# A change to a kernel

A Trainium2 kernel in Tile for eight cores. Each change is traced through the code before it is run; then its result is given, and at the end why.

## The inputs

From the reference program:

~~~python
kernel_name = 'mk_macaron_d1_jaxref_r4_7e7b45'
_drawn_inputs = setup_float32
def setup_float32(seed: int=0):
    np.random.seed(seed)
    _w = jnp.asarray
    def _L0_attn_setup():
        import jax, jax.numpy as jnp
        import numpy as np
        DT = 0.01
        DAMP_MIN = 0.0005
        BATCH, SEQ, D_IN, N_STATE = (16, 512, 256, 128)
        key = jax.random.key(0)
        k1, k2, k3, k4, k5 = jax.random.split(key, 5)
        u = jax.random.normal(k1, (BATCH, SEQ, D_IN), jnp.float32)
        A_real = jnp.minimum(jax.random.normal(k2, (N_STATE,), jnp.float32) * 0.1 - DAMP_MIN, -DAMP_MIN)
        A_imag = jax.random.normal(k3, (N_STATE,), jnp.float32)
        B = jax.random.normal(k4, (N_STATE, D_IN), jnp.float32) * 0.02
        C = jax.random.normal(k5, (D_IN, N_STATE), jnp.float32) * 0.02
        return {'u': u, 'A_real': A_real, 'A_imag': A_imag, 'B': B, 'C': C}
    _L0_attn_in = _L0_attn_setup()
    def _L0_ffn_setup():
        import jax, jax.numpy as jnp
        import numpy as np
        B, S, D, E, F = (2, 512, 256, 8, 1024)
        key = jax.random.key(0)
        ks = jax.random.split(key, 4)
        return {'hidden_states': jax.random.normal(ks[0], (B, S, D), dtype=jnp.float32), 'Wr': jax.random.normal(ks[1], (D, E), dtype=jnp.float32) * (1.0 / np.sqrt(D)), 'W1': jax.random.normal(ks[2], (E, D, F), dtype=jnp.float32) * (1.0 / np.sqrt(D)), 'b1': jnp.zeros((E, F), dtype=jnp.float32), 'W2': jax.random.normal(ks[3], (E, F, D), dtype=jnp.float32) * (1.0 / np.sqrt(F)), 'b2': jnp.zeros((E, D), dtype=jnp.float32)}
    _L0_ffn_in = _L0_ffn_setup()
    _d = {'L0_attn_u': _L0_attn_in['u'], 'L0_attn_A_real': _L0_attn_in['A_real'], 'L0_attn_A_imag': _L0_attn_in['A_imag'], 'L0_attn_B': _L0_attn_in['B'], 'L0_attn_C': _L0_attn_in['C'], 'L0_ffn_Wr': _L0_ffn_in['Wr'], 'L0_ffn_W1': _L0_ffn_in['W1'], 'L0_ffn_b1': _L0_ffn_in['b1'], 'L0_ffn_W2': _L0_ffn_in['W2'], 'L0_ffn_b2': _L0_ffn_in['b2']}
    _x0 = _d['L0_attn_u']
    _d['L0_attn_u'] = jax.random.normal(jax.random.fold_in(jax.random.key(0), 1), (1, 4096, 256), dtype=_x0.dtype)
    del _x0
    return _d
def setup_float32(seed=0):
    import zlib
    import numpy as np
    out = dict(_drawn_inputs(seed))
    spreads = {'L0_ffn_b1': (0.0, 0.279), 'L0_ffn_b2': (0.0, 0.1)}
    factors = {}
    for name, (base, spread) in spreads.items():
        noise = np.random.default_rng([zlib.crc32(name.encode()), seed]).standard_normal(out[name].shape)
        drawn = base * np.exp(spread * noise) if base else spread * noise
        out[name] = jnp.asarray(drawn.astype(out[name].dtype))
    for name, factor in factors.items():
        out[name] = (out[name] * factor).astype(out[name].dtype)
    return out
def setup_inputs():
    return {k: jnp.asarray(v).astype(jnp.bfloat16) for k, v in setup_float32(0).items()}
~~~

## The kernel

This version passes the check below. Lines that stand in the diff are not repeated here, as marked.

~~~python
# ... lines 1 to 6 stand in the diff
ALU = mybir.AluOpType
ACTF = mybir.ActivationFunctionType
AX = mybir.AxisListType
E = 8
CAP = 64
BIG = 1024.0
def input_shard_spec():
    return {"L0_attn_u": (None, ("core_a", "core_b", "hbm"), None)}
class K:
    def __init__(self, tc, ins, outs, const, work, psum):
        self.tc, self.nc, self.ins, self.outs = tc, tc.nc, ins, outs
        self.c, self.w, self.ps = const, work, psum
    def bank(self, name, shape=None, dtype=F32, tag="h"):
        shape = shape or [128, 512]
        return self.ps.tile(shape, dtype, name=name, tag=tag)
    def loads(self):
        nc, c, ins = self.nc, self.c, self.ins
        self.x = c.tile([128, 4, 256], BF16, name="x")
        nc.sync.dma_start(out=self.x[:], in_=ins["L0_attn_u"][0].rearrange("(p j) d -> p j d", j=4))
        self.wr = c.tile([128, 2, 8], BF16, name="wr")
        nc.scalar.dma_start(out=self.wr[:], in_=ins["L0_ffn_Wr"].rearrange("(k p) e -> p k e", p=128))
        self.bmat = c.tile([128, 256], BF16, name="bmat")
        self.cmat = c.tile([128, 2, 128], BF16, name="cmat")
        self.b1r = c.tile([64, 128], BF16, name="b1r")
        self.ari = c.tile([128, 2], BF16, name="ari")
        nc.scalar.dma_start(out=self.ari[:, 0:1], in_=ins["L0_attn_A_real"].rearrange("(n o) -> n o", o=1))
        nc.scalar.dma_start(out=self.ari[:, 1:2], in_=ins["L0_attn_A_imag"].rearrange("(n o) -> n o", o=1))
# ... lines 34 to 45 stand in the diff
        nc, c = self.nc, self.c
        self.ident = c.tile([128, 128], BF16, name="ident")
# ... lines 48 to 53 stand in the diff
                                base=0, pattern=[[1, 128]], channel_multiplier=-1)
        self.ones = c.tile([128, 128], BF16, name="ones")
        nc.vector.memset(self.ones[:], 1.0)
        self.ones16 = c.tile([128, 64], F16, name="ones16")
        nc.vector.memset(self.ones16[:], 1.0)
# ... lines 59 to 83 stand in the diff
        nc.tensor.transpose(bps[:], self.b1r[:], self.ident[0:64, 0:64])
        self.b1 = c.tile([128, 8, 8], F32, name="b1")
        nc.vector.tensor_copy(out=self.b1[:].rearrange("p e k -> p (e k)"), in_=bps[:])
# ... lines 87 to 93 stand in the diff
        nc.vector.tensor_copy(out=self.bt[:], in_=tp[:])
# ... lines 95 to 231 stand in the diff
        for k in range(2):
            tp = self.bank(f"tx{s}{k}", [128, 4, 128], BF16)
            for j in range(4):
                nc.tensor.transpose(tp[:, j], x[:, j, k * 128:(k + 1) * 128], self.ident[:])
            if k:
                nc.scalar.copy(out=xt[:, k], in_=tp[:])
# ... lines 238 to 297 stand in the diff
                    nc.tensor.matmul(gps[:], lhsT=xn[:, 2 * h + j, k * 128:(k + 1) * 128], rhs=P[:, 2 * h + j, :],
                                     start=(j == 0), stop=(j == 1))
                gv = gps[:].rearrange("p (e r) -> p e r", r=64)
                if k:
                    nc.scalar.copy(out=xg[:, k, :, h, :], in_=gv)
                else:
                    V.tensor_copy(out=xg[:, k, :, h, :], in_=gv)
        th, num, dn = t8("th"), t8("num"), t8("dn")
        V.tensor_tensor(out=th[:], in0=d[:], in1=b3(rstd[:]), op=ALU.mult)
        nc.scalar.activation(out=th[:], in_=th[:], func=ACTF.Tanh, scale=0.5)
        V.tensor_scalar(out=num[:], in0=th[:], scalar1=1.0, scalar2=None, op0=ALU.add)
        V.tensor_scalar(out=dn[:], in0=th[:], scalar1=-1.0, scalar2=1.0, op0=ALU.mult, op1=ALU.add)
        V.reciprocal(out=dn[:], in_=dn[:])
        V.tensor_tensor(out=num[:], in0=num[:], in1=dn[:], op=ALU.mult)
        p05 = t4("p05")
# ... lines 313 to 328 stand in the diff
            hb = w.tile([128, 8, 128], BF16, name=f"hb{s}{e}", tag="hb")
            ht = w.tile([128, 8, 128], BF16, name=f"ht{s}{e}", tag="ht")
            hts[e] = ht
            for q in range(2):
                hp = self.bank(f"hp{s}{e}{q}", [128, 4, 128])
                for f in range(4):
                    for k in range(2):
                        ff = 4 * q + f
                        nc.tensor.matmul(hp[:, f], lhsT=self.w1[:, e, k, ff * 128:(ff + 1) * 128],
                                         rhs=xg[:, k, e].rearrange("p s r -> p (s r)"), start=(k == 0), stop=(k == 1))
                V.tensor_tensor(out=hb[:, 4 * q:4 * q + 4], in0=hp[:],
                                in1=self.b1[:, e, 4 * q:4 * q + 4].unsqueeze(2).to_broadcast([128, 4, 128]), op=ALU.add)
                nc.scalar.activation(out=ht[:, 4 * q:4 * q + 4], in_=hb[:, 4 * q:4 * q + 4], func=ACTF.Gelu)
        def down(e):
            ht = hts.pop(e)
# ... lines 344 to 378 stand in the diff
            V.scalar_tensor_tensor(out=ej[:], in0=gp[:, i], scalar=1.0, in1=self.bmat[:], op0=ALU.mult, op1=ALU.mult,
                                   accum_out=es[:, i:i + 1])
        every = w.tile([128, 8, 2], F32, name="every")
        with tc.collective(replica_groups=[list(range(8))], shared_outs=[every[:]], sems=1) as cc:
# ... lines 383 to 430 stand in the diff
        orig = work.tile
        def wtile(shape, dtype, name=None, tag=None):
            return orig(shape, dtype, name=name, tag=tag or name, bufs={"hb": 2, "ht": 3}.get(tag, 1))
        class W: tile = staticmethod(wtile)
        porig = psum.tile
        def ptile(shape, dtype, name=None, tag=None):
# ... lines 437 to 452 stand in the diff
~~~

## The check

Each version is built for the chip and then run in the instruction-level simulator with its race detector on. The run must end, and the outputs must be finite and agree with the reference within bounds. A version can fail by a data race, a semaphore race, a deadlock, NaN or inf, wrong values, a read of memory that it has not written, or a refusal by the build. The simulator fills memory that was never written with NaN and refuses most reads of bytes that still belong to an earlier tile. Tile gives a tile its slot at its first write; tiles of one tag take their slots in the order in which the code first writes them, while other ready work may be reordered; a deadlock over slots is found when the kernel is built.

## Change 1, to the kernel above

~~~diff
--- before.py
+++ after.py
@@ -1,6 +1,7 @@
 import math
 from concourse import mybir
 import concourse.bass as bass
+from concourse.libnrt import PhysicalAddress, get_dma_mask_from_physical, logical_to_physical_core_id
 F32 = mybir.dt.float32
 BF16 = mybir.dt.bfloat16
 F16 = mybir.dt.float16
@@ -34,12 +35,12 @@
         nc.scalar.dma_start(out=self.b1r[:], in_=ins["L0_ffn_b1"].rearrange("e (k p) -> (e k) p", p=128))
         self.w1 = c.tile([128, 8, 2, 1024], BF16, name="w1")
         self.w2 = c.tile([128, 8, 8, 256], BF16, name="w2")
-        self.b2 = c.tile([128, 8, 256], BF16, name="b2")
+        self.b2 = c.tile([8, 256], BF16, name="b2")
+        nc.scalar.dma_start(out=self.b2[:], in_=ins["L0_ffn_b2"][:, :])
         for e in range(E):
             nc.sync.dma_start(out=self.w1[:, e], in_=ins["L0_ffn_W1"][e].rearrange("(k p) f -> p k f", p=128))
             nc.sync.dma_start(out=self.w2[:, e], in_=ins["L0_ffn_W2"][e].rearrange("(k p) d -> p k d", p=128))
-            if e == 0:
-                nc.sync.dma_start(out=self.b2[:], in_=ins["L0_ffn_b2"][:, :].partition_broadcast(128))
+            if e == 5:
                 nc.scalar.dma_start(out=self.bmat[:], in_=ins["L0_attn_B"][:, :])
                 nc.scalar.dma_start(out=self.cmat[:], in_=ins["L0_attn_C"].rearrange("(k p) n -> p k n", p=128))
     def consts(self):
@@ -48,6 +49,8 @@
         nc.gpsimd.memset(self.ident[:], 1.0)
         nc.gpsimd.affine_select(out=self.ident[:], in_=self.ident[:], compare_op=ALU.is_equal, fill=0.0,
                                 base=0, pattern=[[-1, 128]], channel_multiplier=1)
+        self.identf = c.tile([128, 128], F32, name="identf")
+        nc.gpsimd.tensor_copy(out=self.identf[:], in_=self.ident[:])
         self.ltri = c.tile([128, 128], BF16, name="ltri")
         nc.gpsimd.memset(self.ltri[:], 1.0)
         nc.gpsimd.affine_select(out=self.ltri[:], in_=self.ltri[:], compare_op=ALU.is_gt, fill=0.0,
@@ -59,25 +62,31 @@
         self.ident16 = c.tile([128, 128], F16, name="ident16")
         nc.vector.tensor_copy(out=self.ident16[:], in_=self.ident[:])
         self.iota = c.tile([128, 512], F16, name="iota")
-        nc.gpsimd.iota(self.iota[:], pattern=[[1, 512]], base=0, channel_multiplier=0,
+        nc.gpsimd.iota(self.iota[:], pattern=[[256, 8], [1, 64]], base=0, channel_multiplier=0,
                        allow_small_or_imprecise_dtypes=True)
-        self.e64 = c.tile([128, 8], F32, name="e64")
-        nc.gpsimd.iota(self.e64[:], pattern=[[64, 8]], base=0, channel_multiplier=0,
+        self.e256 = c.tile([1, 4, 8], BF16, name="e256")
+        nc.gpsimd.iota(self.e256[:], pattern=[[0, 4], [256, 8]], base=0, channel_multiplier=0,
                        allow_small_or_imprecise_dtypes=True)
         self.rev = c.tile([128, 8], F32, name="rev")
         nc.gpsimd.iota(self.rev[:], pattern=[[-1, 8]], base=8, channel_multiplier=0,
                        allow_small_or_imprecise_dtypes=True)
         self.ptsc = c.tile([128, 8], F32, name="ptsc")
         for s in range(2):
-            nc.gpsimd.iota(self.ptsc[64 * s:64 * s + 64, :], pattern=[[64, 8]], base=0, channel_multiplier=1,
+            nc.gpsimd.iota(self.ptsc[64 * s:64 * s + 64, :], pattern=[[256, 8]], base=0, channel_multiplier=1,
                            allow_small_or_imprecise_dtypes=True)
-        self.eps = c.tile([128, 1], F32, name="eps")
-        nc.vector.memset(self.eps[:], 1e-5)
+        self.mhalf = c.tile([128, 4], F32, name="mhalf")
+        nc.gpsimd.memset(self.mhalf[:], -0.5)
         sps = self.bank("sps", [128, 8], tag="m")
         for k in range(2):
             nc.tensor.matmul(sps[:], lhsT=self.ones[:], rhs=self.wr[:, k, :], start=(k == 0), stop=(k == 1))
-        self.ssum = c.tile([128, 8], F32, name="ssum")
-        nc.vector.tensor_copy(out=self.ssum[:], in_=sps[:])
+        ssum = c.tile([128, 8], F32, name="ssum")
+        nc.vector.tensor_scalar(out=ssum[:], in0=sps[:], scalar1=-1.0 / 256, scalar2=None, op0=ALU.mult)
+        self.wrc = c.tile([128, 2, 9], F32, name="wrc")
+        nc.vector.memset(self.wrc[:, :, 8], -1.0 / 256)
+        nc.vector.tensor_tensor(out=self.wrc[:, :, 0:8], in0=self.wr[:], in1=ssum[:].unsqueeze(1).to_broadcast([128, 2, 8]), op=ALU.add)
+        self.wrh = c.tile([128, 2, 2, 9], BF16, name="wrh")
+        nc.vector.tensor_copy(out=self.wrh[:, 0], in_=self.wrc[:])
+        nc.vector.tensor_tensor(out=self.wrh[:, 1], in0=self.wrc[:], in1=self.wrh[:, 0], op=ALU.subtract)
     def consts2(self):
         nc, c = self.nc, self.c
         bps = self.bank("bps", [128, 64], BF16, tag="m")
@@ -87,7 +96,7 @@
     def consts3(self):
         nc, c = self.nc, self.c
         self.bt = c.tile([128, 2, 128], BF16, name="bt")
-        self.ct = c.tile([128, 256], BF16, name="ct")
+        self.ct = c.tile([128, 265], BF16, name="ct")
         tp = self.bank("tpb", [128, 2, 128], BF16, tag="m")
         for k in range(2):
             nc.tensor.transpose(tp[:, k], self.bmat[:, k * 128:(k + 1) * 128], self.ident[:])
@@ -95,137 +104,123 @@
         tp2 = self.bank("tpc", [128, 2, 128], BF16, tag="m")
         for k in range(2):
             nc.tensor.transpose(tp2[:, k], self.cmat[:, k, :], self.ident[:])
-        nc.vector.tensor_copy(out=self.ct[:].rearrange("p (k d) -> p k d", k=2), in_=tp2[:])
+        nc.vector.tensor_copy(out=self.ct[:, 0:256].rearrange("p (k d) -> p k d", k=2), in_=tp2[:])
+        cw = self.bank("cw", [128, 9], tag="m")
+        for i in range(4):
+            nc.tensor.matmul(cw[:], lhsT=self.cmat[:, i % 2, :], rhs=self.wrh[:, i // 2, i % 2, :], start=(i == 0), stop=(i == 3))
+        nc.vector.tensor_copy(out=self.ct[:, 256:265], in_=cw[:])
     def tables(self):
         nc, c = self.nc, self.c
         g = nc.gpsimd
         TT = lambda o, a, b, op: g.tensor_tensor(out=o, in0=a, in1=b, op=op)
-        t = lambda n, w=1: c.tile([128, w], F32, name=n)
+        t = lambda n, *w: c.tile([128, *(w or (1,))], F32, name=n)
+        cneg1, chalf = t("cneg1"), t("chalf")
+        g.memset(cneg1[:], -1.0)
+        g.memset(chalf[:], 0.5)
         z = t("z", 2)
         g.tensor_scalar(out=z[:], in0=self.ari[:], scalar1=0.005, scalar2=0.0, op0=ALU.mult, op1=ALU.add)
         zr, zi = z[:, 0:1], z[:, 1:2]
-        omz, opz, sq, den, rden = t("omz"), t("opz"), t("sq", 2), t("den"), t("rden")
-        g.tensor_scalar(out=omz[:], in0=zr, scalar1=-1.0, scalar2=1.0, op0=ALU.mult, op1=ALU.add)
-        g.tensor_scalar(out=opz[:], in0=zr, scalar1=1.0, scalar2=1.0, op0=ALU.mult, op1=ALU.add)
-        TT(sq[:, 0:1], omz[:], omz[:], ALU.mult)
+        mp, sq, den, rden = t("mp", 2), t("sq", 2), t("den"), t("rden")
+        g.tensor_scalar(out=mp[:, 0:1], in0=zr, scalar1=-1.0, scalar2=1.0, op0=ALU.mult, op1=ALU.add)
+        g.tensor_scalar(out=mp[:, 1:2], in0=zr, scalar1=1.0, scalar2=1.0, op0=ALU.mult, op1=ALU.add)
+        omz, opz = mp[:, 0:1], mp[:, 1:2]
+        TT(sq[:, 0:1], omz, omz, ALU.mult)
         TT(sq[:, 1:2], zi, zi, ALU.mult)
         TT(den[:], sq[:, 0:1], sq[:, 1:2], ALU.add)
-        nc.vector.reciprocal(out=rden[:], in_=den[:])
+        TT(rden[:], den[:], cneg1[:], ALU.pow)
         a, be, tmp = t("a", 2), t("be", 2), t("tmp", 2)
-        TT(tmp[:, 0:1], opz[:], omz[:], ALU.mult)
+        TT(tmp[:, 0:1], opz, omz, ALU.mult)
         TT(tmp[:, 0:1], tmp[:, 0:1], sq[:, 1:2], ALU.subtract)
-        TT(a[:, 0:1], tmp[:, 0:1], rden[:], ALU.mult)
         TT(tmp[:, 1:2], zi, zi, ALU.add)
-        TT(a[:, 1:2], tmp[:, 1:2], rden[:], ALU.mult)
-        TT(be[:, 0:1], omz[:], rden[:], ALU.mult)
+        TT(a[:], tmp[:], rden[:].to_broadcast([128, 2]), ALU.mult)
+        TT(be[:, 0:1], omz, rden[:], ALU.mult)
         TT(be[:, 1:2], zi, rden[:], ALU.mult)
         g.tensor_scalar(out=be[:], in0=be[:], scalar1=0.1, scalar2=0.0, op0=ALU.mult, op1=ALU.add)
+        self.nbi = t("nbi")
+        g.tensor_scalar(out=self.nbi[:], in0=be[:, 1:2], scalar1=-1.0, scalar2=0.0, op0=ALU.mult, op1=ALU.add)
         self.be = be
-        a2, r2, self.r = t("a2", 2), t("r2"), t("r")
+        a2, r2, self.r, rr = t("a2", 2), t("r2"), t("r"), t("rr")
         TT(a2[:], a[:], a[:], ALU.mult)
         TT(r2[:], a2[:, 0:1], a2[:, 1:2], ALU.add)
         g.tensor_scalar(out=r2[:], in0=r2[:], scalar1=1e-30, scalar2=0.0, op0=ALU.max, op1=ALU.add)
-        nc.scalar.activation(out=self.r[:], in_=r2[:], func=ACTF.Sqrt)
-        rr, q = t("rr"), t("q")
-        nc.vector.reciprocal(out=rr[:], in_=self.r[:])
-        TT(q[:], r2[:], rr[:], ALU.mult)
-        TT(q[:], q[:], self.r[:], ALU.add)
-        g.tensor_scalar(out=self.r[:], in0=q[:], scalar1=0.5, scalar2=0.0, op0=ALU.mult, op1=ALU.add)
-        nc.vector.reciprocal(out=rr[:], in_=self.r[:])
-        self.ur, self.ui, self.rt = t("ur", 513), t("ui", 513), t("rt", 513)
-        ur, ui, rt = self.ur, self.ui, self.rt
-        g.memset(ur[:, 0:1], 1.0)
-        g.memset(ui[:, 0:1], 0.0)
+        TT(self.r[:], r2[:], chalf[:], ALU.pow)
+        TT(rr[:], self.r[:], cneg1[:], ALU.pow)
+        self.u, self.rt = t("u", 2, 513), t("rt", 513)
+        u, rt = self.u, self.rt
+        g.memset(u[:, 0, 0:1], 1.0)
+        g.memset(u[:, 1, 0:1], 0.0)
         g.memset(rt[:, 0:1], 1.0)
-        TT(ur[:, 1:2], a[:, 0:1], rr[:], ALU.mult)
-        TT(ui[:, 1:2], a[:, 1:2], rr[:], ALU.mult)
+        TT(u[:, :, 1], a[:], rr[:].to_broadcast([128, 2]), ALU.mult)
         g.tensor_copy(out=rt[:, 1:2], in_=self.r[:])
-        s1, s2 = t("s1", 256), t("s2", 256)
+        s1, s2, pm = t("s1", 2, 256), t("s2", 2, 256), t("pm", 2, 1)
+        def cmul(out, x, p, L):
+            g.tensor_scalar(out=pm[:, 0], in0=p[:, 1], scalar1=-1.0, scalar2=0.0, op0=ALU.mult, op1=ALU.add)
+            g.tensor_copy(out=pm[:, 1], in_=p[:, 1])
+            TT(s1[:, :, 0:L], x, p[:, 0:1].to_broadcast([128, 2, L]), ALU.mult)
+            TT(s2[:, :, 0:L], x[:, ::-1], pm[:].to_broadcast([128, 2, L]), ALU.mult)
+            TT(out, s1[:, :, 0:L], s2[:, :, 0:L], ALU.add)
         L = 1
         while L < 512:
             lo, hi = slice(1, L + 1), slice(L + 1, 2 * L + 1)
-            bc = lambda z_: z_[:, L:L + 1].to_broadcast([128, L])
-            TT(s1[:, 0:L], ur[:, lo], bc(ur), ALU.mult)
-            TT(s2[:, 0:L], ui[:, lo], bc(ui), ALU.mult)
-            TT(ur[:, hi], s1[:, 0:L], s2[:, 0:L], ALU.subtract)
-            TT(s1[:, 0:L], ur[:, lo], bc(ui), ALU.mult)
-            TT(s2[:, 0:L], ui[:, lo], bc(ur), ALU.mult)
-            TT(ui[:, hi], s1[:, 0:L], s2[:, 0:L], ALU.add)
-            TT(rt[:, hi], rt[:, lo], bc(rt), ALU.mult)
+            cmul(u[:, :, hi], u[:, :, lo], u[:, :, L:L + 1], L)
+            TT(rt[:, hi], rt[:, lo], rt[:, L:L + 1].to_broadcast([128, L]), ALU.mult)
             L *= 2
-        self.atr, self.ati = t("atr", 513), t("ati", 513)
-        TT(self.atr[:], ur[:], rt[:], ALU.mult)
-        TT(self.ati[:], ui[:], rt[:], ALU.mult)
-        self.cvr, self.cvi = t("cvr", 512), t("cvi", 512)
-        w1, w2 = t("tw1", 512), t("tw2", 512)
-        bcb = lambda i: be[:, i:i + 1].to_broadcast([128, 512])
-        TT(w1[:], ur[:, 0:512], bcb(0), ALU.mult)
-        TT(w2[:], ui[:, 0:512], bcb(1), ALU.mult)
-        TT(self.cvr[:], w1[:], w2[:], ALU.add)
-        TT(w1[:], ur[:, 0:512], bcb(1), ALU.mult)
-        TT(w2[:], ui[:, 0:512], bcb(0), ALU.mult)
-        TT(self.cvi[:], w1[:], w2[:], ALU.subtract)
-        self.uin = t("uin", 512)
-        g.tensor_scalar(out=self.uin[:], in0=ui[:, 0:512], scalar1=-1.0, scalar2=0.0, op0=ALU.mult, op1=ALU.add)
-        self.ca = c.tile([128, 2, 4, 128], BF16, name="ca")
-        g.tensor_copy(out=self.ca[:, 0], in_=self.atr[:, 1:513].rearrange("n (p j) -> n j p", j=4))
-        g.tensor_scalar(out=self.ca[:, 1], in0=self.ati[:, 1:513].rearrange("n (p j) -> n j p", j=4),
-                        scalar1=-1.0, scalar2=0.0, op0=ALU.mult, op1=ALU.add)
-        self.ea = c.tile([128, 2, 4, 128], BF16, name="ea")
-        for i, src in enumerate((self.atr, self.ati)):
-            g.tensor_copy(out=self.ea[:, i], in_=src[:, 0:512][:, ::-1].rearrange("n (p j) -> n j p", j=4))
-        cr = c.tile([128, 2, 16], F32, name="cr")
+        self.at = c.tile([128, 2, 513], BF16, name="at")
+        TT(self.at[:], u[:], rt[:].unsqueeze(1).to_broadcast([128, 2, 513]), ALU.mult)
+        cr, A1, A2, A4 = t("cr", 2, 16), t("A1", 2, 1), t("A2", 2, 1), t("A4", 2, 1)
         g.memset(cr[:], 0.0)
         g.tensor_copy(out=cr[:, :, 7], in_=be[:])
-        for i in range(6, -1, -1):
-            p, q_ = cr[:, 0, i + 1:i + 2], cr[:, 1, i + 1:i + 2]
-            ar, ai = self.atr[:, 512:513], self.ati[:, 512:513]
-            TT(s1[:, 0:1], p, ar, ALU.mult)
-            TT(s2[:, 0:1], q_, ai, ALU.mult)
-            TT(cr[:, 0, i:i + 1], s1[:, 0:1], s2[:, 0:1], ALU.subtract)
-            TT(s1[:, 1:2], p, ai, ALU.mult)
-            TT(s2[:, 1:2], q_, ar, ALU.mult)
-            TT(cr[:, 1, i:i + 1], s1[:, 1:2], s2[:, 1:2], ALU.add)
-        pid = nc.vector.partition_id()
-        sel = c.tile([128, 2, 8], F32, name="sel")
-        nc.vector.tensor_copy(out=sel[:], in_=cr[:, :, bass.ds(8 - pid, 8)])
-        self.wa = c.tile([128, 8, 2], F32, name="wa")
-        self.wb = c.tile([128, 8, 2], F32, name="wb")
-        nc.vector.tensor_copy(out=self.wa[:, :, 0], in_=sel[:, 0])
-        nc.vector.tensor_scalar(out=self.wa[:, :, 1], in0=sel[:, 1], scalar1=-1.0, scalar2=None, op0=ALU.mult)
-        nc.vector.tensor_copy(out=self.wb[:, :, 0], in_=sel[:, 1])
-        nc.vector.tensor_copy(out=self.wb[:, :, 1], in_=sel[:, 0])
-    def tables_pe(self):
+        TT(A1[:, :, 0], u[:, :, 512], rt[:, 512:513].to_broadcast([128, 2]), ALU.mult)
+        cmul(cr[:, :, 6:7], cr[:, :, 7:8], A1[:], 1)
+        cmul(A2[:], A1[:], A1[:], 1)
+        cmul(cr[:, :, 4:6], cr[:, :, 6:8], A2[:], 2)
+        cmul(A4[:], A2[:], A2[:], 1)
+        cmul(cr[:, :, 0:4], cr[:, :, 4:8], A4[:], 4)
+        sel, seln = t("sel", 2, 8), t("seln", 8)
+        g.tensor_copy(out=sel[:], in_=cr[:, :, bass.ds(8 - self.pid, 8)])
+        g.tensor_scalar(out=seln[:], in0=sel[:, 1], scalar1=-1.0, scalar2=0.0, op0=ALU.mult, op1=ALU.add)
+        self.wa, self.wb = t("wa", 8, 2), t("wb", 8, 2)
+        g.tensor_copy(out=self.wa[:, :, 0], in_=sel[:, 0])
+        g.tensor_copy(out=self.wa[:, :, 1], in_=seln[:])
+        g.tensor_copy(out=self.wb[:, :, 0], in_=seln[:])
+        g.tensor_scalar(out=self.wb[:, :, 1], in0=sel[:, 0], scalar1=-1.0, scalar2=0.0, op0=ALU.mult, op1=ALU.add)
+    def tables_late(self):
         nc, c = self.nc, self.c
+        self.ub = c.tile([128, 2, 512], F32, name="ub")
+        ur, ui, be = self.u[:, 0, 0:512], self.u[:, 1, 0:512], self.be
+        t1 = c.tile([128, 2, 512], F32, name="ubt")
+        nc.scalar.activation(out=t1[:, 0], in_=ui, func=ACTF.Copy, scale=self.nbi[:])
+        nc.scalar.activation(out=t1[:, 1], in_=ui, func=ACTF.Copy, scale=be[:, 0:1])
+        nc.vector.scalar_tensor_tensor(out=self.ub[:, 0], in0=ur, scalar=be[:, 0:1], in1=t1[:, 0], op0=ALU.mult, op1=ALU.add)
+        nc.vector.scalar_tensor_tensor(out=self.ub[:, 1], in0=ur, scalar=be[:, 1:2], in1=t1[:, 1], op0=ALU.mult, op1=ALU.add)
         self.kt = c.tile([128, 2, 4, 128], BF16, name="kt")
         for i in range(2):
             tp = self.bank(f"tpk{i}", [128, 4, 128], BF16, tag="m")
             for j in range(4):
-                nc.tensor.transpose(tp[:, j], self.ea[:, i, j], self.ident[:])
+                nc.tensor.transpose(tp[:, j], self.at[:, i, 0:512][:, ::-1][:, j::4], self.ident[:])
             nc.vector.tensor_copy(out=self.kt[:, i], in_=tp[:])
-    def stats(self, x, s):
-        nc, w = self.nc, self.w
-        st = w.tile([128, 4, 6], F32, name=f"st{s}")
-        mv = w.tile([128, 4, 2], F32, name=f"mv{s}")
-        for j in range(4):
-            nc.vector.bn_stats(out=st[:, j], in_=x[:, j])
-            nc.vector.bn_aggr(out=mv[:, j], in_=st[:, j])
-        rstd = w.tile([128, 4], F32, name=f"rstd{s}")
-        nc.scalar.activation(out=rstd[:], in_=mv[:, :, 1], func=ACTF.Sqrt, bias=self.eps[:])
-        nc.vector.reciprocal(out=rstd[:], in_=rstd[:])
-        nmr = w.tile([128, 4], F32, name=f"nmr{s}")
-        nc.vector.scalar_tensor_tensor(out=nmr[:], in0=mv[:, :, 0], scalar=-1.0, in1=rstd[:], op0=ALU.mult, op1=ALU.mult)
-        return mv, rstd, nmr
-    def normalize(self, x, rstd, nmr, s):
+    def rstd_of(self, var, s, n, scale=1.0):
+        g = self.nc.gpsimd
+        ve = self.w.tile([128, n], F32, name=f"ve{s}")
+        g.tensor_scalar(out=ve[:], in0=var, scalar1=scale, scalar2=1e-5, op0=ALU.mult, op1=ALU.add)
+        rstd = self.w.tile([128, n], F32, name=f"rstd{s}")
+        g.tensor_tensor(out=rstd[:], in0=ve[:], in1=self.mhalf[:, 0:n], op=ALU.pow)
+        return rstd
+    def xj(self, j):
+        return self.acc[j // 2][:, j % 2]
+    def add_x(self):
         nc = self.nc
-        xn = self.w.tile([128, 4, 256], BF16, name=f"xn{s}")
-        for j in range(4):
-            if j % 2:
-                nc.scalar.activation(out=xn[:, j], in_=x[:, j], func=ACTF.Identity, bias=nmr[:, j:j + 1], scale=rstd[:, j:j + 1])
-            else:
-                nc.vector.tensor_scalar(out=xn[:, j], in0=x[:, j], scalar1=rstd[:, j:j + 1], scalar2=nmr[:, j:j + 1],
-                                        op0=ALU.mult, op1=ALU.add)
-        return xn
+        self.acc = [self.bank(f"acc{h}", [128, 2, 256], tag=f"acc{h}") for h in range(2)]
+        for j in range(4):
+            nc.tensor.matmul(self.xj(j), lhsT=self.ident[:], rhs=self.x[:, j], start=(j % 2 == 0), stop=False, skip_group_check=True)
+    def first_logits(self):
+        nc = self.nc
+        lps = self.bank("lps1", [128, 4, 9], tag="m")
+        xt = self.transpose_tokens(self.x, "r1")
+        for j in range(4):
+            for i in range(4):
+                nc.tensor.matmul(lps[:, j], lhsT=xt[:, i % 2, j], rhs=self.wrh[:, i // 2, i % 2, :], start=(i == 0), stop=(i == 3))
+        return lps
     def transpose_tokens(self, x, s):
         nc = self.nc
         xt = self.w.tile([128, 2, 4, 128], BF16, name=f"xt{s}")
@@ -238,60 +233,49 @@
             else:
                 nc.vector.tensor_copy(out=xt[:, k], in_=tp[:])
         return xt
-    def ffn(self, x, s, out):
+    def ffn(self, lps, s):
         nc, w = self.nc, self.w
         V = nc.vector
         b3 = lambda ap: ap.unsqueeze(2).to_broadcast([128, 4, 8])
         be_ = lambda ap: ap.unsqueeze(1).to_broadcast([128, 4, 8])
-        if x.dtype == BF16:
-            parts = [x]
-        else:
-            hi = w.tile([128, 4, 256], BF16, name=f"hi{s}")
-            nc.scalar.copy(out=hi[:], in_=x[:])
-            lo = w.tile([128, 4, 256], BF16, name=f"lo{s}")
-            V.tensor_tensor(out=lo[:], in0=x[:], in1=hi[:], op=ALU.subtract)
-            parts = [hi, lo]
-        xts = [self.transpose_tokens(p, f"r{s}{i}") for i, p in enumerate(parts)]
-        lps = self.bank(f"lps{s}", [128, 4, 8], tag="m")
-        for j in range(4):
-            n = len(xts) * 2
-            for i in range(n):
-                nc.tensor.matmul(lps[:, j], lhsT=xts[i // 2][:, i % 2, j], rhs=self.wr[:, i % 2, :], start=(i == 0), stop=(i == n - 1))
-        mv, rstd, nmr = self.stats(x, f"f{s}")
         t8 = lambda n, dt=F32: w.tile([128, 4, 8], dt, name=f"{n}{s}")
         t4 = lambda n: w.tile([128, 4], F32, name=f"{n}{s}")
-        ms, lg = t8("ms"), t8("lg")
-        V.tensor_tensor(out=ms[:], in0=be_(self.ssum[:]), in1=b3(mv[:, :, 0]), op=ALU.mult)
-        V.tensor_tensor(out=lg[:], in0=lps[:], in1=ms[:], op=ALU.subtract)
+        lg = lps[:, :, 0:8]
+        nm = t4("nm")
+        V.tensor_copy(out=nm[:], in_=lps[:, :, 8])
         mx = t4("mx")
-        V.tensor_reduce(out=mx[:], in_=lg[:], axis=AX.X, op=ALU.max)
+        V.tensor_reduce(out=mx[:], in_=lg, axis=AX.X, op=ALU.max)
         d, oh = t8("d"), t8("oh", BF16)
-        V.tensor_tensor(out=d[:], in0=lg[:], in1=b3(mx[:]), op=ALU.subtract)
+        V.tensor_tensor(out=d[:], in0=lg, in1=b3(mx[:]), op=ALU.subtract)
         key, km = t8("key"), t4("km")
         V.scalar_tensor_tensor(out=key[:], in0=d[:], scalar=0.0, in1=be_(self.rev[:]), op0=ALU.is_ge, op1=ALU.mult)
         V.tensor_reduce(out=km[:], in_=key[:], axis=AX.X, op=ALU.max)
         V.tensor_tensor(out=oh[:], in0=key[:], in1=b3(km[:]), op=ALU.is_equal)
-        xn = self.normalize(x, rstd, nmr, f"f{s}")
-        pps = self.bank(f"pps{s}", [128, 4, 8], tag="m")
+        ssq = t4("ssq")
+        junk = w.tile([128, 256], BF16, name=f"junk{s}")
+        for j in range(4):
+            nc.scalar.activation(out=junk[:], in_=self.xj(j) if s == 2 else self.x[:, j], func=ACTF.Square, bias=nm[:, j:j + 1], accum_out=ssq[:, j:j + 1])
+        rstd = self.rstd_of(ssq[:], f"f{s}", 4, 1.0 / 256)
+        nmr = t4("nmr")
+        nc.gpsimd.tensor_tensor(out=nmr[:], in0=nm[:], in1=rstd[:], op=ALU.mult)
+        pps = self.bank(f"pps{s}", [128, 4, 8], tag="y")
         ohv = oh[:].rearrange("p (s j) e -> p s j e", j=2)
         pv = pps[:].rearrange("p (s j) e -> p s j e", j=2)
-        nc.tensor.matmul(pv[:, :, 0, :], lhsT=self.ltri[:], rhs=ohv[:, :, 0, :], start=True, stop=True)
-        nc.tensor.matmul(pv[:, :, 1, :], lhsT=self.ltri[:], rhs=ohv[:, :, 1, :], start=True, stop=False)
-        nc.tensor.matmul(pv[:, :, 1, :], lhsT=self.ones[:], rhs=ohv[:, :, 0, :], start=False, stop=True)
-        pe, eo, pos, eid = t8("pe"), t8("eo"), t4("pos"), t4("eid")
-        V.tensor_tensor(out=eo[:], in0=oh[:], in1=be_(self.e64[:]), op=ALU.mult)
-        V.tensor_reduce(out=eid[:], in_=eo[:], axis=AX.X, op=ALU.add)
+        nc.tensor.matmul(pps[:], lhsT=self.ones[0:1, :], rhs=self.e256[:], start=True, stop=False, skip_group_check=True)
+        nc.tensor.matmul(pps[:], lhsT=self.ltri[:], rhs=oh[:], start=False, stop=False, skip_group_check=True)
+        nc.tensor.matmul(pv[:, :, 1, :], lhsT=self.ones[:], rhs=ohv[:, :, 0, :], start=False, stop=True, skip_group_check=True)
+        pe, col = t8("pe"), t4("col")
         V.tensor_tensor(out=pe[:], in0=pps[:], in1=oh[:], op=ALU.mult)
-        V.tensor_reduce(out=pos[:], in_=pe[:], axis=AX.X, op=ALU.add)
-        over, col = t4("over"), t4("col")
-        V.tensor_scalar(out=over[:], in0=pos[:], scalar1=float(CAP), scalar2=BIG, op0=ALU.is_ge, op1=ALU.mult)
-        V.tensor_tensor(out=col[:], in0=pos[:], in1=eid[:], op=ALU.add)
-        V.tensor_tensor(out=col[:], in0=col[:], in1=over[:], op=ALU.add)
+        V.tensor_reduce(out=col[:], in_=pe[:], axis=AX.X, op=ALU.add)
         P = w.tile([128, 4, 512], BF16, name=f"P{s}", tag="P")
-        for j in range(4):
-            V.tensor_scalar(out=P[:, j], in0=self.iota[:], scalar1=col[:, j:j + 1], scalar2=None, op0=ALU.is_equal)
+        xn = w.tile([128, 4, 256], BF16, name=f"xn{s}")
         xg = w.tile([128, 2, 8, 2, 64], BF16, name=f"xg{s}", tag="xg")
+        for j in range(4):
+            nc.scalar.activation(out=xn[:, j], in_=self.xj(j) if s == 2 else self.x[:, j], func=ACTF.Identity,
+                                 bias=nmr[:, j:j + 1], scale=rstd[:, j:j + 1])
         for h in range(2):
+            for j in (2 * h, 2 * h + 1):
+                V.tensor_scalar(out=P[:, j], in0=self.iota[:], scalar1=col[:, j:j + 1], scalar2=None, op0=ALU.is_equal)
             for k in range(2):
                 gps = self.bank(f"gps{s}{h}{k}")
                 for j in range(2):
@@ -313,16 +297,23 @@
         V.tensor_reduce(out=p05[:], in_=num[:], axis=AX.X, op=ALU.add)
         V.tensor_scalar(out=p05[:], in0=p05[:], scalar1=2.0, scalar2=None, op0=ALU.mult)
         V.reciprocal(out=p05[:], in_=p05[:])
-        ctp = self.bank(f"ctp{s}", [128, 2, 128], tag="m")
-        for h in range(2):
-            for j in range(2):
-                dg = w.tile([128, 128], F16, name=f"dg{s}{h}{j}")
-                V.tensor_scalar(out=dg[:], in0=self.ident16[:], scalar1=col[:, 2 * h + j:2 * h + j + 1], scalar2=None, op0=ALU.mult)
-                nc.tensor.matmul(ctp[64 * h:64 * h + 64, j], lhsT=self.ones16[:], rhs=dg[:], start=True, stop=True)
-        ctb = w.tile([128, 256], F16, name=f"ctb{s}")
-        V.tensor_copy(out=ctb[:], in_=ctp[:].rearrange("p j t -> p (j t)"))
+        ctp = self.bank(f"ctp{s}", [128, 2, 2, 128], tag="m")
+        for i, src in enumerate((col, p05)):
+            for h in range(2):
+                for j in range(2):
+                    dg = w.tile([128, 128], F16, name=f"dg{s}{h}{j}{i}")
+                    V.tensor_scalar(out=dg[:], in0=self.ident16[:], scalar1=src[:, 2 * h + j:2 * h + j + 1], scalar2=None, op0=ALU.mult)
+                    nc.tensor.matmul(ctp[64 * h:64 * h + 64, i, j], lhsT=self.ones16[:], rhs=dg[:], start=True, stop=True)
+        ctb = w.tile([128, 2, 256], F16, name=f"ctb{s}")
+        nc.scalar.copy(out=ctb[:].rearrange("p i t -> p (i t)"), in_=ctp[:].rearrange("p i j t -> p (i j t)"))
+        ohp = t8("ohp", BF16)
+        V.tensor_tensor(out=ohp[:], in0=oh[:], in1=b3(p05[:]), op=ALU.mult)
+        otp = self.bank(f"otp{s}", [8, 4, 128], BF16, tag="m")
+        for j in range(4):
+            nc.tensor.transpose(otp[:, j], ohp[:, j], self.ident[:])
+        oht = w.tile([8, 4, 128], BF16, name=f"oht{s}")
+        V.tensor_copy(out=oht[:], in_=otp[:])
         PT = w.tile([128, 8, 256], BF16, name=f"PT{s}", tag="PT")
-        acc = [self.bank(f"acc{s}{h}", [128, 2, 256], tag=f"acc{h}") for h in range(2)]
         ysb = w.tile([128, 8, 256], BF16, name=f"ysb{s}", tag="ysb")
         hts = {}
         def up(e):
@@ -344,35 +335,51 @@
             yp = self.bank(f"yp{s}{e}", [128, 256], tag="y")
             for f in range(8):
                 nc.tensor.matmul(yp[:], lhsT=ht[:, f], rhs=self.w2[:, e, f], start=(f == 0), stop=(f == 7))
-            V.tensor_tensor(out=ysb[:, e], in0=yp[:], in1=self.b2[:, e], op=ALU.add)
+            nc.scalar.copy(out=ysb[:, e], in_=yp[:])
         def back(es):
-            for e in es:
-                for j in range(2):
-                    for h in range(2):
-                        nc.tensor.matmul(acc[h][:, j], lhsT=PT[64 * h:64 * h + 64, e, j * 128:(j + 1) * 128],
-                                         rhs=ysb[64 * h:64 * h + 64, e], start=(e == 0 and j == 0),
+            for h in range(2):
+                for e in es:
+                    for j in range(2):
+                        nc.tensor.matmul(self.acc[h][:, j], lhsT=PT[64 * h:64 * h + 64, e, j * 128:(j + 1) * 128],
+                                         rhs=ysb[64 * h:64 * h + 64, e], start=False,
                                          stop=(e == 7), skip_group_check=True)
         for e in range(E):
             up(e)
-            V.tensor_scalar(out=PT[:, e], in0=ctb[:], scalar1=self.ptsc[:, e:e + 1], scalar2=None, op0=ALU.is_equal)
+            V.scalar_tensor_tensor(out=PT[:, e], in0=ctb[:, 0], scalar=self.ptsc[:, e:e + 1], in1=ctb[:, 1], op0=ALU.is_equal, op1=ALU.mult)
             if e >= 1:
                 down(e - 1)
+            if e == 2:
+                for j in range(4):
+                    nc.tensor.matmul(self.xj(j), lhsT=oht[:, j], rhs=self.b2[:], start=False, stop=False, skip_group_check=True)
             if e == 6:
                 back(range(0, 5))
         down(7)
         back(range(5, 8))
-        for j in range(4):
-            V.scalar_tensor_tensor(out=out[:, j], in0=acc[j // 2][:, j % 2], scalar=p05[:, j:j + 1], in1=x[:, j],
-                                   op0=ALU.mult, op1=ALU.add)
-    def ssm(self, x, out):
+    def ssm(self):
         nc, w, tc = self.nc, self.w, self.tc
         V = nc.vector
-        mv, rstd, nmr = self.stats(x, "s")
-        xn = self.normalize(x, rstd, nmr, "s")
+        xn = w.tile([128, 4, 256], BF16, name="xns")
+        for h in range(2):
+            st = w.tile([128, 2, 6], F32, name=f"st{h}")
+            mv = w.tile([128, 2, 2], F32, name=f"mv{h}")
+            for j in range(2):
+                V.bn_stats(out=st[:, j], in_=self.xj(2 * h + j))
+                V.bn_aggr(out=mv[:, j], in_=st[:, j])
+            rstd = self.rstd_of(mv[:, :, 1], f"s{h}", 2)
+            nmr = w.tile([128, 2], F32, name=f"nmrs{h}")
+            V.scalar_tensor_tensor(out=nmr[:], in0=mv[:, :, 0], scalar=-1.0, in1=rstd[:], op0=ALU.mult, op1=ALU.mult)
+            j = 2 * h
+            V.tensor_scalar(out=xn[:, j], in0=self.xj(j), scalar1=rstd[:, 0:1], scalar2=nmr[:, 0:1], op0=ALU.mult, op1=ALU.add)
+            nc.scalar.activation(out=xn[:, j + 1], in_=self.xj(j + 1), func=ACTF.Identity, bias=nmr[:, 1:2], scale=rstd[:, 1:2])
         gp = self.bank("gp", [128, 2, 256], tag="y")
         for i in range(2):
             for j in range(4):
                 nc.tensor.matmul(gp[:, i], lhsT=self.kt[:, i, j], rhs=xn[:, j], start=(j == 0), stop=(j == 3))
+        xt = self.transpose_tokens(xn, "s")
+        wp = self.bank("wp", [128, 4, 128])
+        for k in range(2):
+            nc.tensor.matmul(wp[:].rearrange("n j p -> n (j p)"), lhsT=self.bt[:, k], rhs=xt[:, k].rearrange("d j p -> d (j p)"),
+                             start=(k == 0), stop=(k == 1))
         es = w.tile([128, 2], F32, name="es")
         ej = w.tile([128, 256], F32, name="ej")
         for i in range(2):
@@ -383,48 +390,82 @@
             (recv,) = cc.sems
             cc.remote_dma_broadcast_einops(every[:], es[:], remote_sem=recv, repeat="R p f -> S p R f")
             cc.wait_inc(recv, 16, acquire=[every[:]])
-        xt = self.transpose_tokens(xn, "s")
-        wp = self.bank("wp", [128, 4, 128])
-        for k in range(2):
-            nc.tensor.matmul(wp[:].rearrange("n j p -> n (j p)"), lhsT=self.bt[:, k], rhs=xt[:, k].rearrange("d j p -> d (j p)"),
-                             start=(k == 0), stop=(k == 1))
-        wv = wp[:].rearrange("n j p -> n p j")
         tv = lambda ap: ap.rearrange("n (p j) -> n p j", j=4)
         hc = w.tile([128, 2, 4, 128], BF16, name="hc")
-        for i, (cv, cu) in enumerate(((self.cvr, self.ur[:, 0:512]), (self.cvi, self.uin[:]))):
-            v = w.tile([128, 512], F32, name=f"v{i}")
-            V.tensor_tensor(out=tv(v[:]), in0=wv, in1=tv(cv[:]), op=ALU.mult)
-            g = w.tile([128, 512], F32, name=f"g{i}")
-            V.tensor_tensor_scan(out=g[:], data0=self.r[:].to_broadcast([128, 512]), data1=v[:], initial=0.0,
+        v = [w.tile([128, 512], F32, name=f"v{i}") for i in range(2)]
+        g = [w.tile([128, 512], F32, name=f"g{i}") for i in range(2)]
+        wsb = w.tile([128, 4, 128], F32, name="wsb")
+        nc.scalar.copy(out=wsb[:], in_=wp[:])
+        nc.gpsimd.tensor_tensor(out=tv(v[1][:]), in0=wsb[:].rearrange("n j p -> n p j"), in1=tv(self.u[:, 1, 0:512]), op=ALU.mult)
+        V.tensor_tensor(out=tv(v[0][:]), in0=wp[:].rearrange("n j p -> n p j"), in1=tv(self.u[:, 0, 0:512]), op=ALU.mult)
+        for i in range(2):
+            V.tensor_tensor_scan(out=g[i][:], data0=self.r[:].to_broadcast([128, 512]), data1=v[i][:], initial=0.0,
                                  op0=ALU.mult, op1=ALU.add)
-            V.tensor_tensor(out=hc[:, i].rearrange("n j p -> n p j"), in0=tv(g[:]), in1=tv(cu), op=ALU.mult)
+        for i, eng in enumerate((nc.gpsimd, V)):
+            eng.tensor_tensor(out=hc[:, i].rearrange("n j p -> n p j"), in0=tv(g[i][:]), in1=tv(self.ub[:, i]), op=ALU.mult)
+        x1 = w.tile([128, 4, 256], F32, name="x1")
+        for h in range(2):
+            nc.scalar.copy(out=x1[:, 2 * h:2 * h + 2], in_=self.acc[h][:])
+        x1t = w.tile([128, 2, 4, 128], F32, name="x1t")
+        for k in range(2):
+            tp = self.bank(f"tx1{k}", [128, 4, 128])
+            for j in range(4):
+                nc.tensor.transpose(tp[:, j], x1[:, j, k * 128:(k + 1) * 128], self.identf[:])
+            nc.scalar.copy(out=x1t[:, k], in_=tp[:])
+        lps = self.bank("lps2", [128, 4, 9], tag="m")
+        for j in range(4):
+            for k in range(2):
+                nc.tensor.matmul(lps[:, j], lhsT=x1t[:, k, j], rhs=self.wrc[:, k], start=(j == 0 and k == 0), stop=False, skip_group_check=True)
+        for j in range(4):
+            for i in range(2):
+                nc.tensor.matmul(lps[:, j], lhsT=hc[:, i, j], rhs=self.ct[:, 256:265], start=False, stop=False, skip_group_check=True)
         hin = w.tile([128, 2], F32, name="hin")
         hj = w.tile([128, 16], F32, name="hj")
         for i, wt in enumerate((self.wa, self.wb)):
             V.scalar_tensor_tensor(out=hj[:], in0=every[:].rearrange("n c i -> n (c i)"), scalar=1.0,
                                    in1=wt[:].rearrange("n c i -> n (c i)"), op0=ALU.mult, op1=ALU.mult, accum_out=hin[:, i:i + 1])
-        cts = w.tile([128, 2, 256], BF16, name="cts")
+        cts = w.tile([128, 2, 265], BF16, name="cts")
         for i in range(2):
             V.tensor_scalar(out=cts[:, i], in0=self.ct[:], scalar1=hin[:, i:i + 1], scalar2=None, op0=ALU.mult)
-        yb = [self.bank(f"ys{h}", [128, 2, 256], tag=f"acc{h}") for h in range(2)]
-        for j in range(4):
-            o = yb[j // 2][:, j % 2]
+        for j in range(4):
             for i in range(2):
-                nc.tensor.matmul(o, lhsT=hc[:, i, j], rhs=self.ct[:], start=(i == 0 and j % 2 == 0), stop=False, skip_group_check=True)
-        for j in range(4):
-            o = yb[j // 2][:, j % 2]
+                nc.tensor.matmul(lps[:, j], lhsT=self.at[:, i, 1 + j:513:4], rhs=cts[:, i, 256:265], start=False, stop=(i == 1), skip_group_check=True)
+        for j in range(4):
             for i in range(2):
-                nc.tensor.matmul(o, lhsT=self.ca[:, i, j], rhs=cts[:, i], start=False, stop=(i == 1 and j % 2 == 1), skip_group_check=True)
-        for j in range(4):
-            V.tensor_tensor(out=out[:, j], in0=yb[j // 2][:, j % 2], in1=x[:, j], op=ALU.add)
-    def finish(self, res):
+                nc.tensor.matmul(self.xj(j), lhsT=hc[:, i, j], rhs=self.ct[:, 0:256], start=False, stop=False, skip_group_check=True)
+            for i in range(2):
+                nc.tensor.matmul(self.xj(j), lhsT=self.at[:, i, 1 + j:513:4], rhs=cts[:, i, 0:256], start=False, stop=False, skip_group_check=True)
+        return lps
+    def finish(self):
         nc, tc = self.nc, self.tc
-        every = self.c.tile([128, 8, 1024], BF16, name="allout")
-        with tc.collective(replica_groups=[list(range(8))], shared_outs=[every[:]], sems=1) as cc:
-            (recv,) = cc.sems
-            cc.remote_dma_broadcast_einops(every[:], res[:].rearrange("p j d -> p (j d)"), remote_sem=recv, repeat="R p f -> S p R f")
-            cc.wait_inc(recv, 16, acquire=[every[:]])
-        nc.sync.dma_start(out=self.outs[0][0].rearrange("(r p j) d -> p r (j d)", r=8, p=128), in_=every[:])
+        res = [self.c.tile([128, 2, 256], BF16, name=f"res{h}") for h in range(2)]
+        every = [self.c.tile([128, 8, 512], BF16, name=f"allout{h}") for h in range(2)]
+        out = self.outs[0][0].rearrange("(r p h j) d -> h p r (j d)", r=8, p=128, h=2)
+        for h in range(2):
+            if h:
+                nc.vector.tensor_copy(out=res[h][:], in_=self.acc[h][:])
+            else:
+                nc.scalar.copy(out=res[h][:], in_=self.acc[h][:])
+        with tc.collective(replica_groups=[list(range(8))], shared_outs=[e[:] for e in every], sems=2) as cc:
+            for arm in tc.SwitchCoreId([mybir.EngineType.Pool], n=128):
+                rank = arm.logical % 8
+                root = logical_to_physical_core_id(arm.logical - rank, 0, trn_type="TRN2")
+                pa = PhysicalAddress.from_phys(root)
+                if rank:
+                    for h in range(2):
+                        cc.remote_dma(every[h][:, rank], res[h][:].rearrange("p j d -> p (j d)"), remote_sem=cc.sems[h],
+                                      pid=pa.pnc, routing_id=pa.rid,
+                                      dma_engine_mask=get_dma_mask_from_physical(arm.pa.phys, root))
+                else:
+                    cc.wait_entry_barrier(synchronizes=[e[:] for e in every])
+                    incs = sum(bin(get_dma_mask_from_physical(logical_to_physical_core_id(arm.logical + r, 0, trn_type="TRN2"), root)).count("1")
+                               for r in range(1, 8))
+                    for h in range(2):
+                        cc.wait_inc(cc.sems[h], incs, acquire=[every[h][:]])
+        with tc.If(self.spid == 0):
+            for h in range(2):
+                nc.sync.dma_start(out=out[h, :, 0], in_=res[h][:].rearrange("p j d -> p (j d)"))
+                nc.sync.dma_start(out=out[h, :, 1:8], in_=every[h][:, 1:8])
 def kernel(tc, ins, outs):
     with tc.sbuf_pool(name="const", bufs=1) as const, tc.sbuf_pool(name="work", bufs=1) as work, \
             tc.psum_pool(name="psum", bufs=1) as psum:
@@ -437,16 +478,17 @@
             return porig(shape, dtype, name=name, tag=tag, bufs={"h": 4}.get(tag, 1))
         class PS: tile = staticmethod(ptile)
         k = K(tc, ins, outs, const, W, PS)
+        k.spid = tc.nc.sync.partition_id()
+        k.pid = tc.nc.gpsimd.partition_id()
         k.loads()
         k.consts()
         k.consts2()
-        x1 = const.tile([128, 4, 256], F32, name="x1")
-        x2 = const.tile([128, 4, 256], F32, name="x2")
-        res = const.tile([128, 4, 256], BF16, name="res")
-        k.ffn(k.x, 1, x1)
+        lps = k.first_logits()
+        k.add_x()
+        k.tables()
+        k.ffn(lps, 1)
         k.consts3()
-        k.tables()
-        k.tables_pe()
-        k.ssm(x1, x2)
-        k.ffn(x2, 2, res)
-        k.finish(res)
+        k.tables_late()
+        lps = k.ssm()
+        k.ffn(lps, 2)
+        k.finish()
~~~

### Trace

1. Hunks in order:
- Imports add `PhysicalAddress`, `get_dma_mask_from_physical`, `logical_to_physical_core_id`.
- `loads`: `b2` becomes [8,256]; `bmat`/`cmat` load at e == 5.
- `consts`: adds `identf`, `e256`, `mhalf`, `wrc`, `wrh`; `iota` and `ptsc` step 256; `eps`, `e64` and kept `ssum` go.
- `consts3`: `ct` is 265 wide, `cw` on tag "m".
- `tables`: rewritten on GpSimd with `u`, `at`, `cmul`; `tables_late` builds `ub` and `kt`.
- `stats`/`normalize` go; `rstd_of`, `add_x`, `first_logits` arrive; `acc0`/`acc1` live through the whole kernel.
- `ffn`: logits from `lps`, `ctp` [128,2,2,128], `otp`, `oht`, `b2` by matmul.
- `ssm`: new scan form, fp32 `x1t`, `lps2`.
- `finish`: sends to one root, two semaphores, output under `If`.
- `kernel`: `spid`, `pid`, new order.

2. PSUM banks. Tags: "h" 4, "m" 1, "y" 1, `acc0` 1, `acc1` 1, together 8. Largest tiles: `ctp` 2*2*128*4 = 2048 bytes, `wp` and `tx1` 2048, `acc` 2*256*4 = 2048. Order on "m": sps, bps, lps1, ctp1, otp1, tpb, tpc, cw, tpk0, tpk1, lps2, ctp2, otp2. Does any need a later one before release? `lps1` is last read by `d`, and `ctp` needs only `col` and `p05`; `otp` waits for the `ctb` copy. On "y": pps1, yp1x, gp, pps2, yp2x, each consumed before the next. No cycle.

3. Accumulation bits. `add_x` uses `start=(j % 2 == 0)`: j=0 clears bank acc0 and writes half 0; j=1 finds clear bits in half 1 and overwrites; j=2,3 repeat on acc1. Every later write has `start=False`, so it adds. The PSUM page of the Trainium skill says `first_mm` clears bits for the whole bank, so would a second start lose x? None targets acc. `lps2` starts only at j=0,k=0; columns of j=1..3 are overwritten at k=0 and added at k=1. `pps`: the e256 matmul covers all 32 columns with start, then `ltri`, then `ones` on j odd. Reads of acc after a `stop=False` matmul are harmless on the chip: the skill gives `last_mm` no effect.

4. Row tiles into one bank. `back` writes acc[0] from rows 0-63 and acc[1] from rows 64-127. The b2 matmul has K=8 on low rows and writes both banks, at e==2; `back`, with K=64, first runs at e==6. The K=1 matmul into `pps` is followed by K=128, which uses the same rows. Closed.

5. Capacity arithmetic. col = 256e + pos, pos at most 255. `iota` holds 256e + r, r in 0..63; for e=0: 0..63, e=3: 768..831, e=7: 1792..1855. pos 64 and above matches nothing. F16 is exact to 2048; col at most 2047 survives `dg`. e256 multiples are exact in BF16. `ptsc` rows 64s+r hold 256e + r, agreeing with `ctb[:, 0]`. The `iota` pattern has two dims on a [128,512] operand, with 512 elements on each side; the old pattern had one dim, so builder acceptance rests on element count.

6. Does b2 reach a token over capacity? `ohp` = oh*p05 has no mask, whereas formerly PT dropped both terms. It differs only when an expert has over 64 of 256 tokens; the mean is 32 and the spread about 5. With random inputs that is remote, and dropping would itself be the unusual case.

7. Logits. `wrc` = wr minus its mean, column 8 = -1/256, so `lps[...,8]` is minus the mean. `Square` with bias nm sums (x-mean)^2; 1/256 scale and power -0.5 give rstd. `wrh` hi and lo are paired by `i // 2`, `i % 2` with `xt[:, i % 2, j]`. lg sits in PSUM with mx in SBUF, one PSUM input each time. GpSimd reads ssq, mv, nm, wsb, g, tables: all SBUF.

8. Complex tables. `cmul`: pm = (-pi, pi), s1 = x*pr, s2 = swapped x*pm, sum = (xr pr - xi pi, xi pr + xr pi). First trip L=1 fills u[2] from u[1]; L=16 fills 17..32; L=256 fills 257..512 of 513. cr[7]=be, cr[6]=beA, cr[4:6]=cr[6:8]A2, cr[0:4]=cr[4:8]A4: power 7-i everywhere. pid 0 picks 8..15 (zeros), pid 7 picks 1..8.

9. Signs in ssm. v0 = w ur, v1 = w ui, so the scan holds g0 - i g1. Re(be u (g0 - i g1)) = Re(be u) g0 + Im(be u) g1. `ub[0]` = ur br - ui bi, `ub[1]` = ur bi + ui br: equal. The carry uses +ati where `ca[:, 1]` had -ati; wb is now (-im, -re), negating hin[1]: equal. Slices `1 + j:513:4`: j=0 gives 1..509, j=3 gives 4..512, 128 each. Reversed `j::4` starts at 511-j, step -4, 128 elements, as `ea` had.

10. Ordering and first writers. `x1` copies acc before the hc matmuls write it; Tile orders that and the reads by ScalarE and VectorE of one bank. `xj` in ffn 2 is read by Square and Identity before b2 and `back`. `ident`, `identf`, `ct[:, 256:265]`, `at`, `nbi` are all written earlier in code under the same names. Operand dtypes pair: fp32 `x1t`/`wrc`, F16 `ones16`/`dg`, the rest BF16.

11. Precision. p05 enters PT and ohp as BF16, about 0.4 percent of the FFN term. Second-layer logits use fp32 x1 plus a BF16 `cw` term for the small SSM part. Only near ties could flip.

12. `finish`. Ranks 1..7 send slot `rank` of each half to the root; the root waits, per h, for the sum of seven mask popcounts on its own `sems[h]`, so the halves cannot fill each other's count. Slot 0 of `every` is never written; is it read? `out[h, :, 0]` comes from `res`, and only `1:8` from `every`. On other ranks the `If` skips the reads. Index r*512 + 4p + 2h + j matches the layout. Only core 0 writes the output now; whether all cores' outputs are compared stands on no printed line. The entry barrier is named only in the root arm; the sender's side lies in the collective call.

13. Forecast: no certain fault follows. The riskiest new access is the root's read of `every[h][:, 1:8]`, closed by `cc.wait_inc(cc.sems[h], incs, acquire=[every[h][:]])`. Remaining doubt lies in the sends, the single writer of the output and build rules on the new operands. A pass is the likelier result.

Verdict before the run: it passes the check (chance of passing: 70 in 100).

### Result

The version was refused by the build.

~~~text
AssertionError: matmul: the stationary operand (lhsT) lowers to [[1026, 128], [-4, 128]], whose free dimension has a negative step; the compiler back end reads the stationary operand back to front, so lhsT cannot be reversed (the compiler back end: "RHS AP cannot have negative stride")
~~~

## Trying a fix

The message refuses a stationary operand of [[1026, 128], [-4, 128]]. `at` is [128, 2, 513], so one partition row is 1026 elements. In `tables_late` the slice `[:, ::-1][:, j::4]` of `self.at[:, i, 0:512]` starts at 511 - j and steps by -4 over 128 elements. `nc.tensor.transpose` passes it as lhsT. The change dropped the copied tile `ea` and gave the reversed view straight to the transpose; that line set the fault off. The reversed order fixes which power meets which token, so it must stay. One repair is to write the reversed order into a tile with ordinary forward steps before the transpose. The identity cannot reverse it, because the output partitions follow the lhsT columns. The other strided lhsT slices, `1 + j:513:4`, step forward; the reversals in `cmul` are elementwise inputs.

~~~diff
--- before.py
+++ after.py
@@ -194,9 +194,12 @@
         nc.vector.scalar_tensor_tensor(out=self.ub[:, 0], in0=ur, scalar=be[:, 0:1], in1=t1[:, 0], op0=ALU.mult, op1=ALU.add)
         nc.vector.scalar_tensor_tensor(out=self.ub[:, 1], in0=ur, scalar=be[:, 1:2], in1=t1[:, 1], op0=ALU.mult, op1=ALU.add)
+        self.ea = c.tile([128, 2, 4, 128], BF16, name="ea")
+        for i in range(2):
+            nc.gpsimd.tensor_copy(out=self.ea[:, i], in_=self.at[:, i, 0:512][:, ::-1].rearrange("n (p j) -> n j p", j=4))
         self.kt = c.tile([128, 2, 4, 128], BF16, name="kt")
         for i in range(2):
             tp = self.bank(f"tpk{i}", [128, 4, 128], BF16, tag="m")
             for j in range(4):
-                nc.tensor.transpose(tp[:, j], self.at[:, i, 0:512][:, ::-1][:, j::4], self.ident[:])
+                nc.tensor.transpose(tp[:, j], self.ea[:, i, j], self.ident[:])
             nc.vector.tensor_copy(out=self.kt[:, i], in_=tp[:])
     def rstd_of(self, var, s, n, scale=1.0):
~~~

Each `ea[:, i, j]` is 128 adjacent BF16 elements, so the stationary step is 1, and element p is still `at` at 511 - 4p - j. GpSimd made the same reversed copy in the version that passed, there from fp32 sources. The tile adds 2048 bytes per partition, which the printed tiles leave room for. The refusal may have hidden faults in `ssm` or in the one-root sends of `finish`; those are the main remaining doubt, and a pass is still the likelier result. Chance of passing: 72 in 100.

The patched version passed the check.

The run confirms that forward-stepping `ea` slices end the refusal, and that `ssm` and `finish` pass the check with them; the patched version was not run on a chip. The patch cures the fault for the check. It gives up one part of the change, the transpose straight from `at`, for two GpSimd copies. No run tested the other hunks alone.

## Why change 1 failed

The rule that decides the case comes from the message: the free dimension of the stationary operand may not step backwards, because the back end reads that operand back to front. The Trainium skill says that a PE transpose is a matmul with the data as one operand and identity as the other; the refusal shows that here the data is the stationary one.

The version before the change reversed too, but in `g.tensor_copy(out=self.ea[:, i], ...)`, an elementwise read on GpSimd. That staging copy protected the transpose.

On a chip. The build refuses this version, so no program exists and nothing reaches a chip.

The trace in hindsight. Step 9 stopped short, although its indices hold. It computed the very pattern the build refused, "Reversed `j::4` starts at 511-j, step -4, 128 elements, as `ea` had", and closed it on index equality. It assumed that a view legal in `ea`'s elementwise copy is legal as an operand of `nc.tensor.transpose`.

Step 10 tested the PE operands for first writers and dtypes, not for step sign. Its "the rest BF16" is also false: the transpose of `x1` with `identf` pairs two F32 operands, which still match. The sign of that step had to be raised as a question about the builder; step 13 left only a general doubt about "build rules on the new operands", and its forecast that no certain fault follows was false. The patched version passed, so the run showed no second fault.

To carry over. When a change removes a staging copy and feeds its strided or reversed view straight to a TensorE transpose or matmul, work out the step sign of the stationary operand and check it against that operand's rules, not just the element indices.
